# Rescheduling of the row-maximum and height-bias chain around attention block boundaries, with a moved output store

A Trainium2 kernel in raw Bass, reviewed for correctness before it was run.

## The reference

~~~python
import numpy as np
import jax
import jax.numpy as jnp
def _softmax(x, axis=-1):
    return jax.nn.softmax(x, axis=axis)
def _gelu(x):
    return jax.nn.gelu(x, approximate=True)
def _silu(x):
    return jax.nn.silu(x)
def _sigmoid(x):
    return jax.nn.sigmoid(x)
def _layernorm(x, axis=-1, eps=1e-5):
    m = jnp.mean(x, axis=axis, keepdims=True)
    v = jnp.var(x, axis=axis, keepdims=True)
    return (x - m) / jnp.sqrt(v + eps)
def _scatter_add(tgt, idx, src, axis=0):
    return tgt.at[idx].add(src)
def _segment_sum(src, seg, n):
    return jax.ops.segment_sum(src, seg, n)
kernel_name = 'mk_metaformer_d1_conv_nchw256_801570'
def setup_inputs(seed: int = 0):
    np.random.seed(seed)
    _w = jnp.asarray
    def _rec_inputs():
        import jax
        import jax.numpy as jnp
        _gk = jax.random.key(seed)
        x = -0.0005207 + 1.001 * jax.random.normal(jax.random.fold_in(_gk, 1), (2, 256, 64, 64), jnp.float32)
        return x
    x = _rec_inputs()
    def _L0_conv_setup():
        import jax, jax.numpy as jnp
        import numpy as np
        B, C, H, W = (2, 256, 64, 64)
        NUM_HEADS = 4
        DIM_HEAD_QK = 64
        DIM_HEAD_V = 64
        DIM_OUT_QK = NUM_HEADS * DIM_HEAD_QK
        DIM_OUT_V = NUM_HEADS * DIM_HEAD_V
        SCALE = DIM_HEAD_QK ** (-0.5)
        def rel_logits_1d(q, rel_k, permute):
            Bh, Hq, Wq, d = q.shape
            R = 2 * Wq - 1
            x = jnp.einsum('bhwd,rd->bhwr', q, rel_k)
            x = x.reshape(-1, Wq, R)
            x_pad = jnp.pad(x, ((0, 0), (0, 0), (0, 1))).reshape(x.shape[0], -1)
            x_pad = jnp.pad(x_pad, ((0, 0), (0, Wq - 1)))
            x_pad = x_pad.reshape(-1, Wq + 1, R)
            x = x_pad[:, :Wq, Wq - 1:]
            x = x.reshape(Bh, Hq, 1, Wq, Wq)
            x = jnp.broadcast_to(x, (Bh, Hq, Hq, Wq, Wq))
            return jnp.transpose(x, permute)
        def pos_embed_rel(q, height_rel, width_rel):
            Bh = q.shape[0]
            qr = q.reshape(Bh, H, W, -1)
            rel_w = rel_logits_1d(qr, width_rel, (0, 1, 3, 2, 4))
            qt = jnp.transpose(qr, (0, 2, 1, 3))
            rel_h = rel_logits_1d(qt, height_rel, (0, 3, 1, 4, 2))
            return (rel_h + rel_w).reshape(Bh, H * W, H * W)
        key = jax.random.key(seed)
        k1, k2, k3, k4 = jax.random.split(key, 4)
        x = jax.random.normal(k1, (B, C, H, W), dtype=jnp.float32)
        qkv_w = jax.random.normal(k2, (2 * DIM_OUT_QK + DIM_OUT_V, C), dtype=jnp.float32) * C ** (-0.5)
        height_rel = jax.random.normal(k3, (2 * H - 1, DIM_HEAD_QK), dtype=jnp.float32) * SCALE
        width_rel = jax.random.normal(k4, (2 * W - 1, DIM_HEAD_QK), dtype=jnp.float32) * SCALE
        return {'x': x, 'qkv_w': qkv_w, 'height_rel': height_rel, 'width_rel': width_rel}
    _L0_conv_all = _L0_conv_setup()
    _L0_conv_in = {k: v for k, v in _L0_conv_all.items() if k in ('qkv_w', 'height_rel', 'width_rel', )}
    del _L0_conv_all
    def _L0_ffn_setup():
        import math
        import jax, jax.numpy as jnp
        import numpy as np
        CAPACITY_FACTOR = 1.25
        key = jax.random.key(seed)
        ks = jax.random.split(key, 5)
        B, L, D, F, E = (8, 8192, 256, 1024, 8)
        h = jax.random.normal(ks[0], (B, L, D), dtype=jnp.float32)
        gate_w = jax.random.normal(ks[1], (D, E), dtype=jnp.float32) * 0.02
        gate_b = jnp.zeros((E,), dtype=jnp.float32)
        w1 = jax.random.normal(ks[2], (E, D, F), dtype=jnp.float32) * (1.0 / math.sqrt(D))
        b1 = jnp.zeros((E, F), dtype=jnp.float32)
        w2 = jax.random.normal(ks[3], (E, F, D), dtype=jnp.float32) * (1.0 / math.sqrt(F))
        b2 = jnp.zeros((E, D), dtype=jnp.float32)
        return {'h': h, 'gate_w': gate_w, 'gate_b': gate_b, 'w1': w1, 'b1': b1, 'w2': w2, 'b2': b2}
    _L0_ffn_all = _L0_ffn_setup()
    _L0_ffn_in = {k: v for k, v in _L0_ffn_all.items() if k in ('gate_w', 'gate_b', 'w1', 'b1', 'w2', 'b2', )}
    del _L0_ffn_all
    return {
        "x": x,
        "L0_conv_qkv_w": _L0_conv_in["qkv_w"],
        "L0_conv_height_rel": _L0_conv_in["height_rel"],
        "L0_conv_width_rel": _L0_conv_in["width_rel"],
        "L0_ffn_gate_w": _L0_ffn_in["gate_w"],
        "L0_ffn_gate_b": _L0_ffn_in["gate_b"],
        "L0_ffn_w1": _L0_ffn_in["w1"],
        "L0_ffn_b1": _L0_ffn_in["b1"],
        "L0_ffn_w2": _L0_ffn_in["w2"],
        "L0_ffn_b2": _L0_ffn_in["b2"],
    }
def reference(x, L0_conv_qkv_w, L0_conv_height_rel, L0_conv_width_rel, L0_ffn_gate_w, L0_ffn_gate_b, L0_ffn_w1, L0_ffn_b1, L0_ffn_w2, L0_ffn_b2):
    import jax
    import jax.numpy as jnp
    def _L0_conv_ref(x, qkv_w, height_rel, width_rel):
        import jax, jax.numpy as jnp
        import numpy as np
        B, C, H, W = (2, 256, 64, 64)
        NUM_HEADS = 4
        DIM_HEAD_QK = 64
        DIM_HEAD_V = 64
        DIM_OUT_QK = NUM_HEADS * DIM_HEAD_QK
        DIM_OUT_V = NUM_HEADS * DIM_HEAD_V
        SCALE = DIM_HEAD_QK ** (-0.5)
        def rel_logits_1d(q, rel_k, permute):
            Bh, Hq, Wq, d = q.shape
            R = 2 * Wq - 1
            x = jnp.einsum('bhwd,rd->bhwr', q, rel_k)
            x = x.reshape(-1, Wq, R)
            x_pad = jnp.pad(x, ((0, 0), (0, 0), (0, 1))).reshape(x.shape[0], -1)
            x_pad = jnp.pad(x_pad, ((0, 0), (0, Wq - 1)))
            x_pad = x_pad.reshape(-1, Wq + 1, R)
            x = x_pad[:, :Wq, Wq - 1:]
            x = x.reshape(Bh, Hq, 1, Wq, Wq)
            x = jnp.broadcast_to(x, (Bh, Hq, Hq, Wq, Wq))
            return jnp.transpose(x, permute)
        def pos_embed_rel(q, height_rel, width_rel):
            Bh = q.shape[0]
            qr = q.reshape(Bh, H, W, -1)
            rel_w = rel_logits_1d(qr, width_rel, (0, 1, 3, 2, 4))
            qt = jnp.transpose(qr, (0, 2, 1, 3))
            rel_h = rel_logits_1d(qt, height_rel, (0, 3, 1, 4, 2))
            return (rel_h + rel_w).reshape(Bh, H * W, H * W)
        qkv = jnp.einsum('bchw,oc->bohw', x, qkv_w)
        q, k, v = jnp.split(qkv, [DIM_OUT_QK, 2 * DIM_OUT_QK], axis=1)
        HW = H * W
        q = q.reshape(B * NUM_HEADS, DIM_HEAD_QK, HW).transpose(0, 2, 1)
        k = k.reshape(B * NUM_HEADS, DIM_HEAD_QK, HW)
        v = v.reshape(B * NUM_HEADS, DIM_HEAD_V, HW).transpose(0, 2, 1)
        attn = jnp.einsum('bnd,bdm->bnm', q, k) * SCALE + pos_embed_rel(q, height_rel, width_rel)
        attn = jax.nn.softmax(attn, axis=-1)
        out = jnp.einsum('bnm,bmd->bnd', attn, v)
        out = out.transpose(0, 2, 1).reshape(B, DIM_OUT_V, H, W)
        return out
    def _L0_ffn_ref(h, gate_w, gate_b, w1, b1, w2, b2):
        import math
        import jax, jax.numpy as jnp
        import numpy as np
        CAPACITY_FACTOR = 1.25
        B, L, D = h.shape
        E = gate_w.shape[1]
        T = B * L
        C = max(1, math.ceil(CAPACITY_FACTOR * T / E))
        x = h.reshape(T, D)
        logits = x @ gate_w + gate_b
        probs = jax.nn.softmax(logits, axis=-1)
        idx = jnp.argmax(probs, axis=-1)
        prb = jnp.take_along_axis(probs, idx[:, None], axis=1)[:, 0]
        one_hot = jax.nn.one_hot(idx, E, dtype=jnp.float32)
        pos = (jnp.cumsum(one_hot, axis=0) * one_hot).sum(-1).astype(jnp.int32) - 1
        kept = pos < C
        pos_safe = jnp.where(kept, pos, C)
        buf = jnp.zeros((E, C, D), dtype=h.dtype).at[idx, pos_safe].set(x, mode='drop')
        hmid = jax.nn.relu(jnp.einsum('ecd,edf->ecf', buf, w1) + b1[:, None, :])
        ybuf = jnp.einsum('ecf,efd->ecd', hmid, w2) + b2[:, None, :]
        pos_g = jnp.minimum(pos, C - 1)
        y_tok = ybuf[idx, pos_g] * (prb * kept)[:, None]
        y = y_tok.reshape(B, L, D)
        y = jnp.nan_to_num(y, nan=0.0, posinf=10000.0, neginf=-10000.0)
        return y
    def _gn(v, G=32, eps=1e-5):
        B_, C_, H_, W_ = v.shape
        g = v.reshape(B_, G, C_ // G, H_, W_)
        m = jnp.mean(g, axis=(2, 3, 4), keepdims=True)
        s = jnp.var(g, axis=(2, 3, 4), keepdims=True)
        return ((g - m) / jnp.sqrt(s + eps)).reshape(v.shape)
    def _ln_c(v, eps=1e-6):
        m = jnp.mean(v, axis=1, keepdims=True)
        s = jnp.var(v, axis=1, keepdims=True)
        return (v - m) / jnp.sqrt(s + eps)
    def _ln_t(v, eps=1e-5):
        m = jnp.mean(v, axis=-1, keepdims=True)
        s = jnp.var(v, axis=-1, keepdims=True)
        return (v - m) / jnp.sqrt(s + eps)
    def _to_tokens(v):
        B_, C_, H_, W_ = v.shape
        return v.reshape(B_, C_, H_ * W_).transpose(0, 2, 1)
    def _from_tokens(t, like):
        B_, C_, H_, W_ = like.shape
        return t.transpose(0, 2, 1).reshape(B_, C_, H_, W_)
    x = x + _L0_conv_ref(_ln_c(x), L0_conv_qkv_w, L0_conv_height_rel, L0_conv_width_rel)
    t = _to_tokens(x)
    t = t + _L0_ffn_ref(_ln_t(t), L0_ffn_gate_w, L0_ffn_gate_b, L0_ffn_w1, L0_ffn_b1, L0_ffn_w2, L0_ffn_b2)
    x = _from_tokens(t, x)
    return x
_drawn_inputs = setup_inputs
def setup_inputs(seed=0):
    import zlib
    import numpy as np
    out = dict(_drawn_inputs(seed))
    spreads = {'L0_ffn_gate_b': (0.0, 0.1), 'L0_ffn_b1': (0.0, 0.613), 'L0_ffn_b2': (0.0, 0.433)}
    factors = {}
    for name, (base, spread) in spreads.items():
        noise = np.random.default_rng([zlib.crc32(name.encode()), seed]).standard_normal(out[name].shape)
        drawn = base * np.exp(spread * noise) if base else spread * noise
        out[name] = jnp.asarray(drawn.astype(out[name].dtype))
    for name, factor in factors.items():
        out[name] = (out[name] * factor).astype(out[name].dtype)
    return out
~~~

## The kernel before

This version passed the check below.

Parts that the change does not touch are left out, as marked.

~~~python
import concourse.bass as bass
from concourse import mybir
from contextlib import ExitStack
F32 = mybir.dt.float32
F16 = mybir.dt.float16
I32 = mybir.dt.int32
U32 = mybir.dt.uint32
ALU = mybir.AluOpType
ACT = mybir.ActivationFunctionType
AX = mybir.AxisListType
P = 128
BATCH, C, SIDE = 2, 256, 64
TOK = SIDE * SIDE
HEADS, DH = 4, 64
KC = C // P
NT = TOK // P
QB = 512
NB = TOK // QB
SUB = QB // P
ROWS = QB // SIDE
UNITS = TOK // (2 * P)
NBUF = 4
VW = 2 * DH + 1
WIN = 2 * SIDE - 1
WINP = SIDE - 1 + P
EXPERTS, FF, CAP = 8, 1024, 1280
TT = BATCH * NT
ST = CAP // P
SLOTS = EXPERTS * CAP
KF = FF // P
NONE = 1 << 20
CHUNKS = [(0, 4), (4, 3), (7, 3)]
S16 = 16.0
QK = S16 * DH ** -0.5
SHIFT = 7.0
POOL_UNITS = UNITS // 4
VEC_UNITS = UNITS - POOL_UNITS
HALVES = 2 * UNITS
AHEAD = 8
U_CHAIN = 12
def halves_in(u, more, more2):
    if u < U_CHAIN:
        return [(1, AHEAD + 2 * u + i) for i in range(2)] if more else []
    return [(2, k) for k in {12: (), 13: (0, 1), 14: (2, 3, 4), 15: (5, 6, 7)}[u]] if more2 else []
def by_pool(u):
    return u % 4 == 3
def vec_index(u):
    return u - (u + 1) // 4
assert VEC_UNITS % 2 == 0
assert AHEAD + 2 * U_CHAIN == HALVES and UNITS == 16
SG = 8
NSG = NT // SG
NG4 = 4
START = 1
def wait_apart(eng, sem, count, passed):
    eng.wait_ge(sem, count)
    eng.sem_inc(passed, 1)
def attention_and_norm(nc, ctx, xt, whead, wv, hrt, wrt, onehots, ident_h, utri, iota_e, gate_w, gate_b, t_dram, xn_dram,
                       slot_tab, out):
    def sb(name, shape, dt):
        return ctx.enter_context(nc.sbuf_tensor(name, shape, dt))
    def sem(name):
        return ctx.enter_context(nc.semaphore(name))
    XN = sb("XN", [P, KC, TOK], F32)
    T = sb("T", [P, NT, C], F32)
    V = sb("V", [P, HEADS, NT, VW + 1], F16)
    VS = sb("VS", [P, NT, VW + 1], F16)
    QA = sb("QA", [P, TOK], F16)
    QBf = sb("QBf", [P, TOK], F16)
    QC = [sb(f"QC{i}", [P, TOK], F16) for i in range(2)]
    KA = sb("KA", [P, TOK], F16)
    KB = sb("KB", [P, TOK], F16)
    KCC = sb("KCC", [P, TOK], F16)
    PH = sb("PH", [P, NBUF, 2, QB], F16)
    PL = sb("PL", [P, NBUF, 2, QB], F16)
    PF = sb("PF", [P, 2, 2, QB], F32)
    PFP = sb("PFP", [P, 2, QB], F32)
    WH = sb("WH", [P, KC, 2 * DH], F32)
    WV = sb("WV", [P, KC, HEADS * DH], F32)
    RELH = sb("RELH", [DH, 2, WINP], F16)
    RELL = sb("RELL", [DH, 2, WINP], F16)
    G = sb("G", [P, SUB, SIDE], F32)
    G2 = sb("G2", [P, SUB, SIDE], F32)
    MROW = sb("MROW", [P, SUB], F32)
    MNEG = sb("MNEG", [P, SUB], F32)
    DIAG = sb("DIAG", [P, SUB, P], F16)
    IDH = sb("IDH", [P, P], F16)
    IDF = sb("IDF", [P, P], F32)
    ONEH = sb("ONEH", [P, P], F16)
    WB = sb("WB", [DH, 2, 2 * P], F16)
    QS = sb("QS", [DH, 2, QB], F16)
    PVS = sb("PVS", [P, SUB, VW], F32)
    PVR = sb("PVR", [P, SUB], F32)
    PVO = G2
    EPS6 = sb("EPS6", [P, 1], F32)
    EPS5 = sb("EPS5", [P, 1], F32)
    MV = sb("MV", [P, NT, 2], F32)
    RSTD = sb("RSTD", [P, NT], F32)
    RSTD2 = sb("RSTD2", [P, NT], F32)
    PLF = PL[:].rearrange("p a b n -> p (a b n)").bitcast(F32)
    XNT = QBf[:].bitcast(F32).rearrange("p (a c) -> p a c", a=2 * NG4)
    REL = PLF[0:DH, 0:2 * WINP].rearrange("p (a w) -> p a w", a=2)
    XTT = PLF[:, 2 * C:6 * C].rearrange("p (a c) -> p a c", a=4)
    STAT = PLF[:, 6 * C:6 * C + 6 * NT].rearrange("p (t s) -> p t s", s=6)
    GW = sb("GW", [P, KC, EXPERTS], F32)
    SP = ctx.enter_context(nc.psum_tensor("SP", [P, 4, 512], F32))
    MX = ctx.enter_context(nc.psum_tensor("MX", [P, 2, 512], F32))
    PV = ctx.enter_context(nc.psum_tensor("PV", [P, 2, 512], F32))
# ... lines 109 to 116 left out
    UT = sb("UT", [P, P], F32)
    ONE = sb("ONE", [P, P], F32)
    GB = sb("GB", [P, EXPERTS], F32)
    IE = sb("IE", [P, EXPERTS], F32)
    IDS = sb("IDS", [P, TT], I32)
    LG = sb("LG", [P, NT, EXPERTS], F32)
    CNT = sb("CNT", [P, EXPERTS], F32)
    ONES_T = sb("ONES_T", [P, NT], F32)
    SCAT = sb("SCAT", [P, NT], I32)
    IDW = sb("IDW", [P, NT, 2], I32)
    EMPTY = PH[:].rearrange("p a b n -> p (a b n)").bitcast(I32)[:, 0:2 * SLOTS // P]
    PFF = PF[:].rearrange("p a b n -> p (a b n)")
    EX, CA, OH, TOTS, POS = (PFF[:, i * NT * EXPERTS:(i + 1) * NT * EXPERTS].rearrange("p (t e) -> p t e", e=EXPERTS)
                             for i in range(5))
    CUM = PFF[:, 5 * NT * EXPERTS:6 * NT * EXPERTS].rearrange("p (e t) -> p e t", e=EXPERTS)
    RTAB = sb("RTAB", [P, 10, NT], F32)
    RNAMES = ("max", "sum", "prob", "code", "pos", "kept", "rel", "rel2", "slot", "w")
# ... lines 134 to 192 left out
    NCONST = 11
    with nc.Block() as block:
        @block.sync
        def _(sp):
            sp.dma_start(REL[:, 0, 0:WIN], hrt).then_inc(s_const, 16)
            sp.dma_start(REL[:, 1, 0:WIN], wrt).then_inc(s_const, 16)
            sp.dma_start(WV[:], wv.rearrange("(k p) n -> p k n", p=P)).then_inc(s_const, 16)
            sp.dma_start(KA[DH:P, :], onehots[0]).then_inc(s_const, 16)
            sp.dma_start(KB[DH:P, :], onehots[0]).then_inc(s_const, 16)
            sp.dma_start(KCC[DH:P, :], onehots[1]).then_inc(s_const, 16)
            sp.dma_start(IDF[:], ident_h).then_inc(s_const, 16)
            sp.dma_start(GW[:], gate_w.rearrange("(k p) e -> p k e", p=P)).then_inc(s_const, 16)
# ... lines 205 to 209 left out
            with sp.Fori(0, BATCH) as b:
                wait_apart(sp, s_td, START + b * 32, s_passed)
                sp.wait_ge(s_lge, START + b)
                sp.dma_start(T[:], xt[bass.ds(b, 1)].rearrange("o (t p) c -> p (o t) c", p=P)).then_inc(s_t, 16)
                with sp.Fori(0, HEADS) as h:
                    sp.wait_ge(s_qkl, START + (b * HEADS + h) * NB)
                    sp.dma_start(WH[:], whead[bass.ds(h, 1)].rearrange("o (k p) n -> p (o k) n", p=P)).then_inc(s_wh, 16)
                sp.wait_ge(s_out, START + (b + 1) * (HEADS * NB))
                sp.dma_start(t_dram[bass.ds(b * NT, NT)].rearrange("t p c -> p t c"), T[:]).then_inc(s_td, 16)
                sp.dma_start(out[bass.ds(b * NT, NT)].rearrange("t p c -> p t c"), T[:]).then_inc(s_td, 16)
                for g in range(NT // NG4):
                    sp.wait_ge(s_tn, (b * 2 + 1) * NT + (g + 1) * NG4)
                    half = XNT[:, (g % 2) * NG4:(g % 2 + 1) * NG4, :]
                    sp.dma_start(xn_dram[bass.ds(b * NT + g * NG4, NG4)].rearrange("t p c -> p t c"), half)\
                      .then_inc(s_xd[g % 2], 16)
            sp.wait_ge(s_td, START + BATCH * 32)
            sp.wait_ge(s_zero, 16)
            for i in range(2):
                sp.wait_ge(s_xd[i], START + BATCH * (NT // NG4 // 2) * 16)
        @block.gpsimd
        def _(pool):
            nc.gpsimd.memset(ONEH[:], 1.0)
            nc.gpsimd.memset(REL[:, :, WIN:WINP], 0.0)
            nc.gpsimd.memset(EPS6[:], 1e-6)
            nc.gpsimd.memset(EPS5[:], 1e-5)
# ... lines 235 to 243 left out
            with pool.Fori(0, BATCH) as b:
                def windows(h, n, j):
# ... lines 246 to 251 left out
                    nc.gpsimd.tensor_copy(QS[:, 0, :], QA[0:DH, bass.ds(j * QB, QB)])
                    nc.gpsimd.tensor_copy(QS[:, 1, :], QC[0][0:DH, bass.ds(j * QB, QB)]).then_inc(s_win, 1)
                def low_units(n, lo, hi):
                    for i in range(lo, hi):
                        wait_apart(pool, s_e, n * UNITS + 4 * i + 4 + NBUF, s_passed)
                        nc.gpsimd.tensor_tensor(PL[:, 3, :, :], PFP[:], PH[:, 3, :, :], ALU.subtract).then_inc(s_plp, 1)
                with pool.Fori(0, HEADS) as h:
# ... lines 259 to 266 left out
                for t in range(NT):
                    nc.gpsimd.indirect_dma_start(slot_tab, bass.IndirectOffsetOnAxis(ap=SCAT[:, t:t + 1], axis=0),
                                                 IDW[:, t, :], None, bounds_check=SLOTS - 1, oob_is_err=False)\
                      .then_inc(s_sc, 16)
                pool.wait_ge(s_sc, (b + 1) * (NT * 16))
                pool.sem_inc(s_scd, 1)
            pool.wait_ge(s_sc, TT * 16)
        @block.tensor
        def _(pe):
            mm = nc.tensor.matmul
            def cols(j, size=QB):
                return bass.ds(j * size, size)
            def scores(n, j, jq, u, buf_unit, halves=((), ())):
                bank = 2 * (buf_unit % 2)
                pe.wait_ge(s_e, n * UNITS + buf_unit + NBUF - 1)
                for i in range(2):
                    t = 2 * u + i
                    for d, k in halves[i]:
                        max_half(n + d, j + d, k)
                    out = SP[:, bank + i, :]
                    mm(out, KA[:, t * P:(t + 1) * P], QA[:, cols(jq)], start=True, stop=False)
                    mm(out, KB[:, t * P:(t + 1) * P], QBf[:, cols(jq)], start=False, stop=False)
                    last = mm(out, KCC[:, t * P:(t + 1) * P], QC[t // (NT // 2)][:, cols(jq)], start=False, stop=True)
                last.then_inc(s_s, 1)
            def add_values(n, u):
                if by_pool(u):
                    pe.wait_ge(s_plp, START + n * POOL_UNITS + u // 4 + 1)
                else:
                    pe.wait_ge(s_pl, n * VEC_UNITS + vec_index(u) + 1 + NBUF)
                if u == 0:
                    pe.wait_ge(s_pvs, START + n)
# ... lines 298 to 306 left out
                last.then_inc(s_pv, 1)
            def max_half(n, j, k):
                pe.wait_ge(s_mxr, n * HALVES + k + 1)
                if k == 0:
                    pe.wait_ge(s_rhl, START + n)
                mm(MX[:, k % 2, :], QA[:, bass.ds(j * QB + (k // 8) * P, P)], KA[:, (k % 8) * QB:(k % 8 + 1) * QB],
                   start=True, stop=True).then_inc(s_mx, 1)
            def height_by_token(n):
                pe.wait_ge(s_mxr, (n + 1) * HALVES + 2)
                pe.wait_ge(s_win, n + 1)
                for ns in range(SUB):
# ... lines 318 to 320 left out
                last.then_inc(s_rh, 1)
            def height_minus_max(n):
                pe.wait_ge(s_diag, START + n + 1)
                for ns in range(SUB):
# ... lines 325 to 341 left out
            with pe.Fori(0, BATCH) as b:
# ... lines 343 to 364 left out
                with pe.Fori(0, HEADS) as h:
                    hh = b * HEADS + h
                    pe.wait_ge(s_wh, (hh + 1) * 16)
                    wait_apart(pe, s_e, hh * (NB * UNITS) + NBUF, s_passed)
                    for c in range(NB):
                        pe.wait_ge(s_qkl, START + hh * NB + max(c - 3, 0))
# ... lines 371 to 375 left out
                    for g in range(NB):
                        wait_apart(pe, s_rwl, START + hh * NB + max(g - 3, 0), s_passed)
                        for w in range(ROWS):
# ... lines 379 to 382 left out
                            mm(out, hi, qh, start=(w == 0), stop=False, skip_group_check=True)
                            mm(out, lo, qh, start=False, stop=False, skip_group_check=True)
                            last = mm(out, hi, ql, start=False, stop=True, skip_group_check=True)
                        last.then_inc(s_rw, 1)
                    pe.wait_ge(s_rwl, START + (hh + 1) * NB)
                    n0 = hh * NB
                    pe.wait_ge(s_rhl, START + n0)
                    def max_pair(jj, k, banks):
                        for i in range(2):
                            last = mm(banks[:, i, :], QA[:, jj * QB + (k // 8) * P:jj * QB + (k // 8 + 1) * P],
                                      KA[:, (k % 8 + i) * QB:(k % 8 + i + 1) * QB], start=True, stop=True)
                        last.then_inc(s_mx, 2)
                    for k in range(0, HALVES, 2):
                        if k >= 6:
                            pe.wait_ge(s_mxr, n0 * HALVES + 2 + k - 4)
                        max_pair(0, k, pair_banks(k))
                    height_by_token(n0)
                    for k in range(0, AHEAD, 2):
                        if k == AHEAD - 2:
                            height_minus_max(n0)
                        if k >= 4:
                            pe.wait_ge(s_mxr, (n0 + 1) * HALVES + 2 + k - 2)
                        max_pair(1, k, ahead_banks(k))
                    pe.wait_ge(s_dup, hh + 1)
                    pe.wait_ge(s_rhl, START + n0 + 1)
                    scores(n0, 0, 0, 0, 0)
                    pe.wait_ge(s_mxr, (n0 + 1) * HALVES + 2 + AHEAD)
                    scores(n0, 0, 0, 1, 1)
                    def block_of(n, j, more, more2):
                        for u in range(UNITS):
                            now = halves_in(u, more, more2)
                            inner = ([], []) if u == U_CHAIN + 1 else (now[0:1], now[1:2])
                            if u == U_CHAIN and more:
                                height_by_token(n + 1)
                            if u < UNITS - 2:
                                scores(n, j, j, u + 2, u + 2, inner)
                            elif more:
                                if u == UNITS - 2:
                                    pe.wait_ge(s_rhl, START + n + 2)
                                scores(n, j, j + 1, u + 2 - UNITS, u + 2, inner)
                            for d, k in now[len(inner[0] + inner[1]):]:
                                max_half(n + d, j + d, k)
                            if u == U_CHAIN and more:
                                height_minus_max(n + 1)
                            add_values(n, u)
                    with pe.Fori(0, NB - 2) as j:
                        block_of(n0 + j, j, True, True)
                    block_of(n0 + NB - 2, NB - 2, True, False)
                    block_of(n0 + NB - 1, NB - 1, False, False)
                def logits(t):
                    pe.wait_ge(s_te, START + (b * 2 + 1) * NT + t + 1)
                    for k in range(KC):
                        last = mm(MX[:, 0, t * EXPERTS:(t + 1) * EXPERTS], XTT[:, t % 4, k * P:(k + 1) * P], GW[:, k, :],
                                  start=(k == 0), stop=(k == KC - 1))
                    last.then_inc(s_lg, 1)
# ... lines 438 to 445 left out
                mm(SP[:, 0, 0:NT * EXPERTS], UT[:], oh, start=True, stop=True)
                mm(SP[:, 1, 0:NT * EXPERTS], ONE[:], oh, start=True, stop=True).then_inc(s_cnt, 1)
        @block.scalar
        def _(act):
            A = nc.scalar.activation
            def exp_unit(n, buf_unit):
                w = n * UNITS + buf_unit
                act.wait_ge(s_s, w + 1)
                act.wait_ge(s_pv, w + 1)
                if by_pool(buf_unit):
                    wait_apart(act, s_plp, START + n * POOL_UNITS + buf_unit // 4, s_passed)
                    pf = PFP[:]
                else:
                    act.wait_ge(s_pl, n * VEC_UNITS + vec_index(buf_unit) + NBUF - 1)
                    pf = PF[:, vec_index(buf_unit) % 2, :, :]
                src = SP[:, 2 * (buf_unit % 2):2 * (buf_unit % 2) + 2, :]
                A(PH[:, buf_unit % NBUF, :, :], src, ACT.Exp, scale=1.0 / (S16 * S16))
                A(pf, src, ACT.Exp, scale=1.0 / (S16 * S16)).then_inc(s_e, 1)
            def height_high(n, j):
                wait_apart(act, s_r, START + n + 1, s_passed)
                for i in range(2):
                    last = A(QC[i][DH:DH + 32, bass.ds(j * QB, QB)], MX[32 * i:32 * i + 32, 1, :], ACT.Copy)
                last.then_inc(s_rhh, 1)
            def diagonal(n):
                act.wait_ge(s_rel, 3)
                act.wait_ge(s_r, START + n)
# ... lines 472 to 480 left out
            with act.Fori(0, BATCH) as b:
                def root(phase, g):
                    act.wait_ge(s_mv, (b * 2 + phase) * NSG + g + 1)
                    A(RSTD[:, g * SG:(g + 1) * SG], MV[:, g * SG:(g + 1) * SG, 1], ACT.Sqrt,
                      bias=(EPS5 if phase else EPS6)[:]).then_inc(s_ts, 1)
                root(0, 0)
                root(0, 1)
# ... lines 488 to 493 left out
                for t in range(NT):
                    if t % SG == 0 and 0 < t < NT - SG:
                        root(0, t // SG + 1)
                    act.wait_ge(s_tx, b * (2 * NT) + t + 1)
                    A(XN[:, :, t * P:(t + 1) * P], SP[:, t % 4, 0:C].rearrange("p (k n) -> p k n", k=KC), ACT.Copy).then_inc(s_te, 1)
                    if t % 2 and t >= 5:
                        value_high((t - 5) // 2)
                value_high(NT // 2 - 2)
                value_high(NT // 2 - 1)
                with act.Fori(0, HEADS) as h:
                    hh = b * HEADS + h
                    for c in range(NB):
                        col = slice(c * QB, (c + 1) * QB)
                        act.wait_ge(s_qk, hh * NB + c + 1)
                        A(QA[0:DH, col], SP[0:DH, c % 4, :], ACT.Copy, scale=S16)
                        A(KA[0:DH, col], SP[DH:P, c % 4, :], ACT.Copy, scale=QK).then_inc(s_qkh, 1)
                    for g in range(NB):
                        act.wait_ge(s_rw, hh * NB + g + 1)
                        A(QA[DH:P, :].rearrange("p (h w) -> p w h", w=SIDE)[:, g * ROWS:(g + 1) * ROWS, :],
                          SP[0:DH, g % 4, :].rearrange("p (w h) -> p w h", w=ROWS), ACT.Copy).then_inc(s_rwh, 1)
                    n0 = hh * NB
                    A(VS[:, :, 0:VW], V[:, bass.ds(h, 1), :, 0:VW].rearrange("p o t v -> p (o t) v"), ACT.Copy)
                    for i in range(2):
                        wait_apart(act, s_xd[i], START + b * (NT // NG4 // 2 * 16), s_passed)
                    A(QBf[0:DH, :], QA[0:DH, :], ACT.Copy)
                    A(KCC[0:DH, :], KA[0:DH, :], ACT.Copy)
                    wait_apart(act, s_qkl, START + (hh + 1) * NB, s_passed)
                    A(QC[1][0:DH, :], QC[0][0:DH, :], ACT.Copy).then_inc(s_dup, 1)
                    diagonal(n0)
                    height_high(n0, 0)
                    exp_unit(n0, 0)
                    exp_unit(n0, 1)
                    def block_of(n, j, more):
                        for u in range(UNITS):
                            if u == U_CHAIN and more:
                                diagonal(n + 1)
                            if u < UNITS - 2 or more:
                                exp_unit(n, u + 2)
                            if u == U_CHAIN and more:
                                height_high(n + 1, j + 1)
                        act.wait_ge(s_pv, (n + 1) * UNITS + NBUF)
                        act.wait_ge(s_out, START + n)
                        for i in range(2):
                            last = A(PVS[:, 2 * i:2 * i + 2, :], PV[:, i, 0:2 * VW].rearrange("p (s v) -> p s v", s=2), ACT.Copy)
                        last.then_inc(s_pvs, 1)
                    with act.Fori(0, NB - 1) as j:
                        block_of(n0 + j, j, True)
                    block_of(n0 + NB - 1, NB - 1, False)
                root(1, 0)
                root(1, 1)
                for t in range(NT):
                    if t % SG == 0 and 0 < t < NT - SG:
                        root(1, t // SG + 1)
                    act.wait_ge(s_tx, b * (2 * NT) + NT + t + 1)
                    act.wait_ge(s_lg, START + b * NT + max(t - 3, 0))
                    A(XTT[:, t % 4, :], SP[:, t % 4, 0:C], ACT.Copy).then_inc(s_te, 1)
                act.wait_ge(s_sh, b + 1)
                A(EX[:], LG[:], ACT.Exp).then_inc(s_ex, 1)
        @block.vector
        def _(dve):
            def low_unit(n, buf_unit):
                if by_pool(buf_unit):
                    return
                dve.wait_ge(s_e, n * UNITS + buf_unit + 1 + NBUF)
                nc.vector.tensor_tensor(PL[:, buf_unit % NBUF, :, :], PF[:, vec_index(buf_unit) % 2, :, :], PH[:, buf_unit % NBUF, :, :],
                                        ALU.subtract).then_inc(s_pl, 1)
            def reduce_half(n, k):
                dve.wait_ge(s_mx, n * HALVES + k + 1)
                nc.vector.tensor_reduce(G[:, k // 8, (k % 8) * 8:(k % 8 + 1) * 8],
                                        MX[:, k % 2, :].rearrange("p (h w) -> p h w", w=SIDE), AX.X, ALU.max).then_inc(s_mxr, 1)
            def row_maximum(n):
                dve.wait_ge(s_rh, n + 1)
                rh = MX[:, 0, 0:SUB * (SIDE + 1)].rearrange("p (s w) -> p s w", s=SUB)
                dve.wait_ge(s_mxr, (n + 1) * HALVES + 2)
                nc.vector.scalar_tensor_tensor(G2[0:64], rh[0:64, :, 1:SIDE + 1], S16, G[0:64], ALU.mult, ALU.add)
                nc.vector.scalar_tensor_tensor(G2[64:P], rh[64:P, :, 0:SIDE], S16, G[64:P], ALU.mult, ALU.add).then_inc(s_g2, 1)
# ... lines 570 to 573 left out
                nc.vector.tensor_scalar(MNEG[:], MROW[:], -1.0 / S16, S16 * SHIFT, ALU.mult, ALU.add).then_inc(s_mneg, 1)
            def height_low(n, j):
                col = bass.ds(j * QB, QB)
                dve.wait_ge(s_rhh, n + 1)
                for i in range(2):
                    last = nc.vector.tensor_tensor(QC[i][DH + 32:P, col], MX[32 * i:32 * i + 32, 1, :], QC[i][DH:DH + 32, col],
                                                   ALU.subtract)
                last.then_inc(s_rhl, 1)
            dve.wait_ge(s_rel, 1)
            nc.vector.tensor_tensor(RELL[:], REL[:], RELH[:], ALU.subtract).then_inc(s_rel, 1)
            with dve.Fori(0, BATCH) as b:
# ... lines 585 to 625 left out
                with dve.Fori(0, HEADS) as h:
                    hh = b * HEADS + h
                    for c in range(NB):
                        col = slice(c * QB, (c + 1) * QB)
                        dve.wait_ge(s_qkh, hh * NB + c + 1)
                        nc.vector.scalar_tensor_tensor(QC[0][0:DH, col], SP[0:DH, c % 4, :], S16, QA[0:DH, col], ALU.mult,
                                                       ALU.subtract)
                        nc.vector.scalar_tensor_tensor(KB[0:DH, col], SP[DH:P, c % 4, :], QK, KA[0:DH, col], ALU.mult,
                                                       ALU.subtract).then_inc(s_qkl, 1)
                    for g in range(NB):
                        def wide(t):
                            return t[DH:P, :].rearrange("p (h w) -> p w h", w=SIDE)[:, g * ROWS:(g + 1) * ROWS, :]
                        dve.wait_ge(s_rwh, hh * NB + g + 1)
                        nc.vector.tensor_tensor(wide(QBf), SP[0:DH, g % 4, :].rearrange("p (w h) -> p w h", w=ROWS), wide(QA),
                                                ALU.subtract).then_inc(s_rwl, 1)
                    n0 = hh * NB
                    def reduce_pair(n, k, banks):
                        dve.wait_ge(s_mx, n * HALVES + k + 2)
                        nc.vector.tensor_reduce(G[:, k // 8, (k % 8) * 8:(k % 8 + 2) * 8],
                                                banks.rearrange("p a (h w) -> p (a h) w", w=SIDE), AX.X, ALU.max).then_inc(s_mxr, 2)
                    for k in range(0, HALVES, 2):
                        reduce_pair(n0, k, pair_banks(k))
                    row_maximum(n0)
                    for k in range(0, AHEAD, 2):
                        if k == AHEAD - 2:
                            height_low(n0, 0)
                        reduce_pair(n0 + 1, k, ahead_banks(k))
                    low_unit(n0, 0)
                    def attention_out(n, j):
                        dve.wait_ge(s_pvs, START + n + 1)
                        nc.vector.reciprocal(PVR[:], PVS[:, :, DH]).then_inc(s_pvr, 1)
                        nc.vector.tensor_tensor(PVO[:], PVS[:, :, 0:DH], PVS[:, :, DH + 1:VW], ALU.add).then_inc(s_pvo, 1)
                        dve.wait_ge(s_pvr, n + 1)
                        dve.wait_ge(s_pvo, n + 1)
                        for ns in range(SUB):
                            res = T[:, bass.ds(j * SUB + ns, 1), bass.ds(h * DH, DH)].rearrange("p o d -> p (o d)")
                            last = nc.vector.scalar_tensor_tensor(res, PVO[:, ns, :], PVR[:, ns:ns + 1], res, ALU.mult, ALU.add)
                        last.then_inc(s_out, 1)
                    def block_of(n, j, more, more2, out):
                        for u in range(UNITS):
                            now = halves_in(u, more, more2)
                            early = 0 if u == U_CHAIN + 1 else 2
                            for d, k in now[:early]:
                                reduce_half(n + d, k)
                            if u == U_CHAIN and more:
                                row_maximum(n + 1)
                            if u < UNITS - 1 or more:
                                low_unit(n, u + 1)
                            for d, k in now[early:]:
                                reduce_half(n + d, k)
                            if u == U_CHAIN and more:
                                height_low(n + 1, j + 1)
                            if u == 2 and out:
                                attention_out(n - 1, j - 1)
                    block_of(n0, 0, True, True, False)
                    with dve.Fori(1, NB - 2) as j:
                        block_of(n0 + j, j, True, True, True)
                    block_of(n0 + NB - 2, NB - 2, True, False, True)
                    block_of(n0 + NB - 1, NB - 1, False, False, True)
                    attention_out(n0 + NB - 1, NB - 1)
                dve.wait_ge(s_out, START + (b + 1) * (HEADS * NB))
                token_norm(1, lambda t: None)
                dve.wait_ge(s_lg, START + (b + 1) * NT)
                nc.vector.tensor_copy(LG[:].rearrange("p t e -> p (t e)"), MX[:, 0, 0:NT * EXPERTS]).then_inc(s_lge, 1)
                steps = [0]
                NSTEPS = 18
# ... lines 692 to 699 left out
                V_ = nc.vector
# ... lines 701 to 733 left out
def build(nc, xt, whead, wv, hrt, wrt, onehots, ident, utri, iota_e, gate_w, gate_b, w1, b1, w2, b2, out):
    t_dram = nc.dram_tensor("t_dram", [TT, P, C], F32, kind="Internal").ap()
    xn_dram = nc.dram_tensor("xn_dram", [TT, P, C], F32, kind="Internal").ap()
    slot_tab = nc.dram_tensor("slot_tab", [SLOTS, 2], I32, kind="Internal").ap()
# ... lines 738 to 742 left out
def experts(nc, ctx, ident, w1, b1, w2, b2, xn_dram, t_dram, slot_tab, out):
    XS, WS, HS = 16.0, 256.0, 16.0
    NY = 5
    NPC = 8
    PIECE = KC * FF // NPC
    FMAX = 3.4028234663852886e38
    NCH = len(CHUNKS)
    HU = NCH * KF
    SPLIT_AT = {(3 * q) // 2: q for q in range(2 * NPC)}
    TURN_AT = {0: 0, 2: 1, 4: 2, 6: 3, 8: 4, 16: 5, 18: 6, 20: 7, 22: 8}
    LAST_TURN = ST - 1
    POOL_PIECES = (1, 4, 7, 10, 13)
    VEC_PIECES = tuple(q for q in range(2 * NPC) if q not in POOL_PIECES)
    NVP, NPP = len(VEC_PIECES), len(POOL_PIECES)
    VEC_W1, POOL_W1 = (len([q for q in pieces if q < NPC]) for pieces in (VEC_PIECES, POOL_PIECES))
    assert len(TURN_AT) == ST - 1 and max(SPLIT_AT) < HU
    def sb(name, shape, dt):
        return ctx.enter_context(nc.sbuf_tensor(name, shape, dt))
    def sem(name):
        return ctx.enter_context(nc.semaphore(name))
    ID = sb("ID", [P, P], F32)
    SLOT = sb("SLOT", [P, SLOTS // P, 2], I32)
    FROM = sb("FROM", [P, SLOTS // P], I32)
    XC = sb("XC", [P, 2, ST], I32)
    TC = sb("TC", [P, ST], I32)
    OC = sb("OC", [P, ST], I32)
    XG = sb("XG", [P, ST, C], F32)
    TG = sb("TG", [P, ST, C], F32)
    XTH = sb("XTH", [P, 2, KC, CAP], F16)
    XTL = sb("XTL", [P, 2, KC, CAP], F16)
# ... lines 773 to 779 left out
    HH = sb("HH", [P, NCH, KF, 512], F16)
    HL = sb("HL", [P, NCH, KF, 512], F16)
    HF = sb("HF", [P, 2, 512], F32)
    YT = sb("YT", [P, C], F32)
    YP_ = sb("YP_", [P, C], F32)
    YN_ = sb("YN_", [P, C], F32)
    MP = sb("MP", [P, C], I32)
    MN = sb("MN", [P, C], I32)
    LIM = sb("LIM", [P, 2, C], F32)
    YS = sb("YS", [P, NY, C], F32)
    OS = sb("OS", [P, NY, C], F32)
    PS = ctx.enter_context(nc.psum_tensor("PS", [P, 8, 512], F32))
    TRP, HP, YP = PS[:, 0:2, :], PS[:, 2:5, :], PS[:, 5:8, :]
# ... lines 793 to 822 left out
    with nc.Block() as block:
# ... lines 824 to 834 left out
        def _(sp):
# ... lines 836 to 838 left out
            def load_w1(m):
                sp.dma_start(W1F[:].rearrange("p (k f) -> p k f", k=KC),
                             w1[bass.ds(m, 1)].rearrange("o (k p) f -> p (o k) f", p=P)).then_inc(s_w1, 16)
            def load_w2(m):
                sp.dma_start(W2F[:].rearrange("p (k c) -> p k c", k=KF),
                             w2[bass.ds(m, 1)].rearrange("o (k p) c -> p (o k) c", p=P)).then_inc(s_w2, 16)
            load_w1(0)
            load_w2(0)
# ... lines 847 to 860 left out
        def _(pool):
# ... lines 862 to 864 left out
            def split_low(m, par, q):
                wait_apart(pool, s_wh, m * (2 * NPC) + q + 1, s_passed)
                src, lo, hi = piece(par, q)
                nc.gpsimd.tensor_scalar(src, src, WS, None, ALU.mult).then_inc(s_ws, 1)
                wait_apart(pool, s_ws, m * NPP + POOL_PIECES.index(q) + 1, s_passed)
                nc.gpsimd.tensor_tensor(lo, src, hi, ALU.subtract).then_inc(s_wlp, 1)
            def take_index(m, par):
                nc.gpsimd.tensor_copy(XC[:, par, :], FROM[:, bass.ds(m * ST, ST)]).then_inc(s_xc, 1)
                wait_apart(pool, s_xc, m + 1, s_passed)
            def gather(m, par, s):
# ... lines 875 to 880 left out
            def finish(m, s):
# ... lines 882 to 887 left out
                nc.gpsimd.indirect_dma_start(rows_out, bass.IndirectOffsetOnAxis(ap=OC[:, s:s + 1], axis=0), OS[:, s % NY, :],
                                             None, bounds_check=TT * P - 1, oob_is_err=False).then_inc(s_od[s % NY], 16)
            nc.gpsimd.memset(LIM[:, 0], 10000.0)
            nc.gpsimd.memset(LIM[:, 1], -10000.0).then_inc(s_lim, 1)
# ... lines 892 to 898 left out
            for s in range(ST):
                gather(1, 1, s)
            def body(m, par, more, more2):
                def split(q):
                    if more:
# ... lines 904 to 908 left out
                nc.gpsimd.tensor_copy(TC[:], FROM[:, bass.ds(m * ST, ST)])
                nc.gpsimd.tensor_copy(OC[:], SLOT[:, bass.ds(m * ST, ST), 0]).then_inc(s_oc, 1)
                if more2:
                    wait_apart(pool, s_xt, (m + 1) * ST + ST, s_passed)
# ... lines 913 to 936 left out
        def _(pe):
# ... lines 938 to 945 left out
            def turn(mt, s):
# ... lines 947 to 950 left out
                last.then_inc(s_xt, 1)
            def body(m, par, more, more2):
                pe.wait_ge(s_wl, START + (m + 1) * NVP)
                pe.wait_ge(s_wlp, START + (m + 1) * NPP)
# ... lines 955 to 997 left out
        def _(act):
            A = nc.scalar.activation
            def split_high(m, par, q):
                act.wait_ge(s_w1 if q < NPC else s_w2, (m + 1) * 16)
                act.wait_ge(s_y, m * ST)
                src, _, hi = piece(par, q)
                A(hi, src, ACT.Copy, scale=WS).then_inc(s_wh, 1)
            def turned(mt, par, s):
                act.wait_ge(s_xt, mt * ST + s + 1 + ST)
                A(XTH[:, par, :, s * P:(s + 1) * P], TRP[:, s % 2, 0:C].rearrange("p (k n) -> p k n", k=KC), ACT.Copy,
                  scale=XS).then_inc(s_xh, 1)
            def body(m, par, more, more2):
                for c in range(NCH):
                    t0, nt = CHUNKS[c]
# ... lines 1012 to 1035 left out
        def _(dve):
            V_ = nc.vector
# ... lines 1038 to 1043 left out
            def turned(mt, par, s):
                dve.wait_ge(s_xh, mt * ST + s + 1)
                V_.scalar_tensor_tensor(XTL[:, par, :, s * P:(s + 1) * P], TRP[:, s % 2, 0:C].rearrange("p (k n) -> p k n", k=KC),
                                        XS, XTH[:, par, :, s * P:(s + 1) * P], ALU.mult, ALU.subtract).then_inc(s_xl, 1)
            def body(m, par, more, more2):
                def low(c):
                    t0, nt = CHUNKS[c]
# ... lines 1051 to 1059 left out
                def rows(c):
                    t0, nt = CHUNKS[c]
                    for s in range(t0, t0 + nt):
# ... lines 1063 to 1072 left out
                        V_.tensor_scalar(MP[:], YP_[:], FMAX, None, ALU.is_gt)
                        V_.tensor_scalar(MN[:], YN_[:], -FMAX, None, ALU.is_lt).then_inc(s_y3, 1)
                        wait_apart(dve, s_y3, n + 1, s_passed)
                        V_.copy_predicated(YP_[:], MP[:], LIM[:, 0])
# ... lines 1077 to 1088 left out
            dve.wait_ge(s_idx, 16)
            V_.tensor_scalar(FROM[:], SLOT[:, :, 0], TT * P - 1, None, ALU.min).then_inc(s_from, 1)
            for q in range(2 * NPC):
                split_low(0, 0, q)
# ... lines 1093 to 1097 left out
def kernel(**inputs):
# ... lines 1099 to 1108 left out
    arrays = {
# ... lines 1110 to 1117 left out
        "iota_e": np.tile(np.arange(EXPERTS, 0, -1, dtype=np.float32), (P, 1)),
# ... lines 1119 to 1126 left out
    for name, a in arrays.items():
        a = np.ascontiguousarray(a)
        feeds["in_" + name] = a
        args.append(nc.dram_tensor("in_" + name, a.shape, mybir.dt.from_np(a.dtype), kind="ExternalInput").ap())
    out = nc.dram_tensor("out_dram", (TT, P, C), F32, kind="ExternalOutput").ap()
# ... lines 1132 to 1136 left out
~~~

## The change

The change shortens the stall where one 512-query block hands over to the next. Six instead of eight row-maximum halves are computed ahead; the displaced halves become third halves at units 6 and 10. The height chain is spread over units 12 and 13 behind the score and exp work. The first score unit of the next block starts its two query-key products before the height rows are ready and waits only ahead of the third product. The store of T to `out` is issued after the normalised-token stores, so those go out sooner.

~~~diff
--- before.py
+++ after.py
@@ -35,20 +35,21 @@
 SHIFT = 7.0
 POOL_UNITS = UNITS // 4
 VEC_UNITS = UNITS - POOL_UNITS
 HALVES = 2 * UNITS
-AHEAD = 8
+AHEAD = 6
 U_CHAIN = 12
 def halves_in(u, more, more2):
     if u < U_CHAIN:
-        return [(1, AHEAD + 2 * u + i) for i in range(2)] if more else []
-    return [(2, k) for k in {12: (), 13: (0, 1), 14: (2, 3, 4), 15: (5, 6, 7)}[u]] if more2 else []
+        first = AHEAD + 2 * u + (u > 6) + (u > 10)
+        return [(1, first + i) for i in range(3 if u in (6, 10) else 2)] if more else []
+    return [(2, k) for k in {12: (), 13: (), 14: (0, 1, 2, 3), 15: (4, 5)}[u]] if more2 else []
 def by_pool(u):
     return u % 4 == 3
 def vec_index(u):
     return u - (u + 1) // 4
 assert VEC_UNITS % 2 == 0
-assert AHEAD + 2 * U_CHAIN == HALVES and UNITS == 16
+assert AHEAD + 2 * U_CHAIN + 2 == HALVES and UNITS == 16
 SG = 8
 NSG = NT // SG
 NG4 = 4
 START = 1
@@ -215,14 +216,14 @@
                     sp.wait_ge(s_qkl, START + (b * HEADS + h) * NB)
                     sp.dma_start(WH[:], whead[bass.ds(h, 1)].rearrange("o (k p) n -> p (o k) n", p=P)).then_inc(s_wh, 16)
                 sp.wait_ge(s_out, START + (b + 1) * (HEADS * NB))
                 sp.dma_start(t_dram[bass.ds(b * NT, NT)].rearrange("t p c -> p t c"), T[:]).then_inc(s_td, 16)
-                sp.dma_start(out[bass.ds(b * NT, NT)].rearrange("t p c -> p t c"), T[:]).then_inc(s_td, 16)
                 for g in range(NT // NG4):
                     sp.wait_ge(s_tn, (b * 2 + 1) * NT + (g + 1) * NG4)
                     half = XNT[:, (g % 2) * NG4:(g % 2 + 1) * NG4, :]
                     sp.dma_start(xn_dram[bass.ds(b * NT + g * NG4, NG4)].rearrange("t p c -> p t c"), half)\
                       .then_inc(s_xd[g % 2], 16)
+                sp.dma_start(out[bass.ds(b * NT, NT)].rearrange("t p c -> p t c"), T[:]).then_inc(s_td, 16)
             sp.wait_ge(s_td, START + BATCH * 32)
             sp.wait_ge(s_zero, 16)
             for i in range(2):
                 sp.wait_ge(s_xd[i], START + BATCH * (NT // NG4 // 2) * 16)
@@ -275,10 +276,21 @@
         def _(pe):
             mm = nc.tensor.matmul
             def cols(j, size=QB):
                 return bass.ds(j * size, size)
-            def scores(n, j, jq, u, buf_unit, halves=((), ())):
+            def scores(n, j, jq, u, buf_unit, halves=((), ()), height=None):
                 bank = 2 * (buf_unit % 2)
+                if height:
+                    pe.wait_ge(s_e, n * UNITS + buf_unit + NBUF - 1)
+                    for t in (0, 1):
+                        out = SP[:, bank + t, :]
+                        mm(out, KA[:, t * P:(t + 1) * P], QA[:, cols(jq)], start=True, stop=False)
+                        mm(out, KB[:, t * P:(t + 1) * P], QBf[:, cols(jq)], start=False, stop=False)
+                    height()
+                    for t in (0, 1):
+                        last = mm(SP[:, bank + t, :], KCC[:, t * P:(t + 1) * P], QC[0][:, cols(jq)], start=False, stop=True)
+                    last.then_inc(s_s, 1)
+                    return
                 pe.wait_ge(s_e, n * UNITS + buf_unit + NBUF - 1)
                 for i in range(2):
                     t = 2 * u + i
                     for d, k in halves[i]:
@@ -396,34 +408,35 @@
                         if k >= 6:
                             pe.wait_ge(s_mxr, n0 * HALVES + 2 + k - 4)
                         max_pair(0, k, pair_banks(k))
                     height_by_token(n0)
-                    for k in range(0, AHEAD, 2):
-                        if k == AHEAD - 2:
-                            height_minus_max(n0)
-                        if k >= 4:
-                            pe.wait_ge(s_mxr, (n0 + 1) * HALVES + 2 + k - 2)
+                    for k in range(0, 4, 2):
                         max_pair(1, k, ahead_banks(k))
+                    height_minus_max(n0)
+                    pe.wait_ge(s_mxr, (n0 + 1) * HALVES + 2 + 2)
+                    def first_height():
+                        pe.wait_ge(s_rhl, START + n0 + 1)
                     pe.wait_ge(s_dup, hh + 1)
-                    pe.wait_ge(s_rhl, START + n0 + 1)
-                    scores(n0, 0, 0, 0, 0)
-                    pe.wait_ge(s_mxr, (n0 + 1) * HALVES + 2 + AHEAD)
+                    scores(n0, 0, 0, 0, 0, height=first_height)
+                    pe.wait_ge(s_mxr, (n0 + 1) * HALVES + 2 + 4)
+                    for k in range(4, AHEAD):
+                        max_half(n0 + 1, 1, k)
                     scores(n0, 0, 0, 1, 1)
                     def block_of(n, j, more, more2):
                         for u in range(UNITS):
                             now = halves_in(u, more, more2)
-                            inner = ([], []) if u == U_CHAIN + 1 else (now[0:1], now[1:2])
-                            if u == U_CHAIN and more:
-                                height_by_token(n + 1)
+                            inner = ([], []) if u == U_CHAIN + 2 else (now[0:1], now[1:2])
                             if u < UNITS - 2:
                                 scores(n, j, j, u + 2, u + 2, inner)
                             elif more:
-                                if u == UNITS - 2:
+                                def next_height():
                                     pe.wait_ge(s_rhl, START + n + 2)
-                                scores(n, j, j + 1, u + 2 - UNITS, u + 2, inner)
+                                scores(n, j, j + 1, u + 2 - UNITS, u + 2, inner, next_height if u == UNITS - 2 else None)
                             for d, k in now[len(inner[0] + inner[1]):]:
                                 max_half(n + d, j + d, k)
                             if u == U_CHAIN and more:
+                                height_by_token(n + 1)
+                            if u == U_CHAIN + 1 and more:
                                 height_minus_max(n + 1)
                             add_values(n, u)
                     with pe.Fori(0, NB - 2) as j:
                         block_of(n0 + j, j, True, True)
@@ -524,13 +537,13 @@
                     exp_unit(n0, 0)
                     exp_unit(n0, 1)
                     def block_of(n, j, more):
                         for u in range(UNITS):
-                            if u == U_CHAIN and more:
-                                diagonal(n + 1)
                             if u < UNITS - 2 or more:
                                 exp_unit(n, u + 2)
                             if u == U_CHAIN and more:
+                                diagonal(n + 1)
+                            if u == U_CHAIN + 1 and more:
                                 height_high(n + 1, j + 1)
                         act.wait_ge(s_pv, (n + 1) * UNITS + NBUF)
                         act.wait_ge(s_out, START + n)
                         for i in range(2):
@@ -645,12 +658,13 @@
                                                 banks.rearrange("p a (h w) -> p (a h) w", w=SIDE), AX.X, ALU.max).then_inc(s_mxr, 2)
                     for k in range(0, HALVES, 2):
                         reduce_pair(n0, k, pair_banks(k))
                     row_maximum(n0)
-                    for k in range(0, AHEAD, 2):
-                        if k == AHEAD - 2:
-                            height_low(n0, 0)
+                    for k in range(0, 4, 2):
                         reduce_pair(n0 + 1, k, ahead_banks(k))
+                    height_low(n0, 0)
+                    for k in range(4, AHEAD):
+                        reduce_half(n0 + 1, k)
                     low_unit(n0, 0)
                     def attention_out(n, j):
                         dve.wait_ge(s_pvs, START + n + 1)
                         nc.vector.reciprocal(PVR[:], PVS[:, :, DH]).then_inc(s_pvr, 1)
@@ -663,18 +677,18 @@
                         last.then_inc(s_out, 1)
                     def block_of(n, j, more, more2, out):
                         for u in range(UNITS):
                             now = halves_in(u, more, more2)
-                            early = 0 if u == U_CHAIN + 1 else 2
+                            early = 0 if u == U_CHAIN + 2 else 2
                             for d, k in now[:early]:
                                 reduce_half(n + d, k)
                             if u == U_CHAIN and more:
                                 row_maximum(n + 1)
                             if u < UNITS - 1 or more:
                                 low_unit(n, u + 1)
                             for d, k in now[early:]:
                                 reduce_half(n + d, k)
-                            if u == U_CHAIN and more:
+                            if u == U_CHAIN + 1 and more:
                                 height_low(n + 1, j + 1)
                             if u == 2 and out:
                                 attention_out(n - 1, j - 1)
                     block_of(n0, 0, True, True, False)
~~~

## The check

The check is the build for the chip, then a run in the instruction-level simulator with its race detector on. The run must end, and the outputs must be finite and agree with the reference within bounds. The ways it can end:

A. it passes
B. a data race: two accesses to the same memory (SBUF, PSUM or DRAM) that nothing orders, a PSUM bank conflict among them
C. a semaphore race: a wait that different increments can meet, or an increment or clear that is not ordered with a wait and can change what the wait sees
D. deadlock or hang: instructions wait on each other for ever, whether the build finds the cycle, the simulator stops, or the run times out
E. NaN or inf turns up in an output or on the way
F. wrong values: finite, but they differ from the reference by more than the check allows
G. a read of memory that was never written or still holds another tile's data, or an access out of bounds
H. the build refuses the kernel: no space, an operand or instruction that the hardware rules do not allow, or a check of the builder such as low-precision accumulation
I. the chip stops the program with an error

## The review, before the run

**Half numbering.** With `AHEAD = 6`, `halves_in` gives 6–17 for u=0..5, 18–20 at u=6, 21–26 for u=7..9, 27–29 at u=10 and 30, 31 at u=11. Halves 0–3 of block n+2 come at u=14 and 4, 5 at u=15. Each of the 32 occurs once and in order. At u=6 and u=10 the third half follows `scores` on PE and `low_unit` on DVE. That `low_unit` is unit 7 or 11, which belongs to the pool and returns at once. PE and DVE agree on order.

**MX banks.** `max_half` waits for `s_mxr >= n*HALVES + k + 1`. The other `+ 2` waits imply a starting value of 2, so half k-2 has been reduced before its bank is rewritten. `height_by_token(n+1)` at u=12 waits for `(n+2)*HALVES + 2`, which DVE reaches at u=11. Bank 1 is read by `height_high`, then `height_low`. Half 0 of n+2 waits for `s_rhl >= START + n + 2`, which follows both readers.

**Cycle search, units 12–15.**
- PE u=12: scores 14 needs exp 12; `height_by_token`; values 12 needs low 12 from DVE u=11.
- DVE u=12: `row_maximum` needs `s_rh`, then low 13.
- ACT u=12: exp 14 needs scores 14, values through 10 and vector low index 9 (unit 12). `diagonal` then needs the maximum from DVE.
- PE u=13: scores 15 needs exp 13; `height_minus_max` needs `s_diag`.
- ACT u=13: exp 15 needs scores 15, values through 11 and pool unit 11; then `height_high`.
- DVE u=13: low 14, then `height_low`.
- PE u=14: the first two products need exp 14; the third waits for `s_rhl`. Halves 0–3 follow and DVE reduces them at u=14.
- ACT u=14: exp 16 needs values through 12, already issued.

No edge points backward. Unit 15 on the pool feeds none of the height chain. In the last two blocks `more` and `more2` gate all engines alike.

**Split score unit.** `bank` is 0 for buffer units 0 and 16. The `s_e` wait gives exps through unit 14, so SP banks 0 and 1 are free. Two accumulation groups are open, but in different banks; the Trainium skill's PSUM page makes the zero region one bank by quadrant, so neither start clears the other. The third product adds with `start=False, stop=True`. Tiles 0 and 1 use `QC[0]`, matching `t // (NT // 2)`. The dropped `halves` argument is empty at u=14. `s_s` rises once, on the last matmul.

**Head start.** This deserves the least trust, because `ahead_banks` is not shown. The old waits freed pair k-4 before pair k, so two pair buffers alternate. The old scores 0 ran while pair 6 could be unreduced, so pairs 2 and 6 cannot share SP 0–1. New scores 0 waits for `+ 2 + 2` (pair 0 reduced), and scores 1 comes after `+ 2 + 4` (pairs 0 and 2 reduced). That covers any mapping the old version allowed.

Halves 4 and 5 write MX after `first_height` has waited for `s_rhl`. DVE runs pairs 0 and 2, `height_low`, halves 4 and 5, then low 0. That matches PE, and ACT waits for nothing later. `s_dup` still precedes all reads of QBf, KCC and QC by the scores.

**Other buffers.** G is overwritten at u=14, after `row_maximum` at u=12 on the same engine and its wait for `s_g2`, which covers the reads of G. The G2/PVO alias is used at u=2 and u=12, with DVE's own waits between the uses. DIAG is guarded by `s_r`. QC columns for j+1 are written before `s_rhl`.

**Moved store.** T is loaded again only after `s_td >= START + b*32`, which counts both stores. The final wait remains `START + BATCH*32`. T was already being read by DMA while the second normalisation ran, so the later store adds no writer. The XNT stores keep their `s_tn` waits and `s_xd` counts.

**Numerics and build.** Each bank's product order is unchanged. There are no new buffers, dtypes or shapes, and both asserts hold (6+24+2=32). No uninitialised read appears.

Chances: A 88%, B 4%, C 2%, D 3%, E 0.5%, F 1%, G 0.5%, H 1%, I 0%.
Forecast: A.

## The result

The version passed the check.

## Which parts matter

Each of these was run through the same check:

- the change without its part at lines 39 to 44 (from `AHEAD = 8`) of the kernel before: was refused by the build ("AssertionError:  /   line 50, in <module>: assert AHEAD + 2 * U_CHAIN + 2 == HALVES and UNITS == 16")
- the change without its part at lines 50 to 225 (from `assert AHEAD + 2 * U_CHAIN == HALVES and UNITS == 16`) of the kernel before: was refused by the build ("AssertionError:  /   line 51, in <module>: assert AHEAD + 2 * U_CHAIN == HALVES and UNITS == 16")

## Why

The run decides the outcome: this version passed. The two runs with a part left out were both refused by the asserts on the half count (8+24+2 is 34, and 6+24 is 30, against 32). They show that the asserts guard the number of halves. They say nothing about the schedule, which the code has to explain.

**Half numbering.** `first = AHEAD + 2 * u + (u > 6) + (u > 10)` gives 18–20 at u=6, 21–26 for u=7 to 9, 27–29 at u=10 and 30–31 at u=11. With 0–5 done ahead, each half occurs once and in order. The assert counts halves but does not check their order. With `(u >= 6)` half 18 would be skipped. PE would wait for `s_mxr` before half 20 while DVE waited for `s_mx` before reducing half 19, and both would stall (not run).

**The chain over units 12 and 13.**
- At u=12 PE issues scores 14 and then `height_by_token`. DVE runs `row_maximum`. ACT runs exp 14 and then `diagonal`.
- At u=13 PE issues scores 15 and then `height_minus_max`. ACT runs exp 15 and then `height_high`. DVE runs low 14 and then `height_low`.
- At u=14 PE first waits for `s_rhl` between the second and third products; where half 0 follows, `max_half` repeats that wait, which is then already met.
- The score and exp work stands ahead of each chain step, and in the printed lines each wait is met by a step already passed. In particular `add_values` 14 needs low 14, which stands before `height_low` on DVE.

**u=14 and the ignored argument.** The `height` path of `scores` never uses `halves`. This is safe because `inner` is empty at `U_CHAIN + 2`. Had PE kept `U_CHAIN + 1`, halves 0 and 1 of the block after next would never be issued. PE would wait in `max_half` 2 for half 0 to be reduced, while DVE waited for half 0 to be written (not run).

**u=15.** Half 4 needs half 2 reduced, and half 5 needs half 3. DVE reduces both at u=14. Scores 17 needs exp 15, which ACT issues at u=13.

**Two open groups.** Tiles 0 and 1 accumulate in `SP[:, bank + t, :]`, so each has its own bank. The Trainium skill's page "PSUM — Partial Sum Buffer" makes a starting matmul clear the written bits of one bank in the quadrants it writes, so neither start disturbs the other. In a shared bank the second start would clear the first tile's bits in every quadrant it writes, even where the columns differ. Only the last matmul increments `s_s`, so ACT cannot read a partial sum.

**Early products.** They read KA, QA, KB and QBf, none of which the printed lines of the height chain write. The rows that `height_high` and `height_low` write lie in QC; of the three products only the third reads them, after `s_rhl`.

**Start of a head.** The old wait for `s_rhl` before scores 0 implied that pairs 0, 2 and 4 were reduced, since DVE ran `height_low` after them. The new code writes SP before that wait, so it adds `pe.wait_ge(s_mxr, (n0 + 1) * HALVES + 2 + 2)`, which means pair 0 is reduced. If pair 0 lies in SP banks 0 and 1, leaving this line out would let PE write banks DVE may still be reading (not run). Halves 4 and 5 go to MX after `first_height`, when the height rows have been read.

**Moved store.** The reload of T waits for `s_td` at `START + b * 32`, which counts both stores. The last wait, `START + BATCH * 32`, holds the end of SP's part of this block until `out` has landed.

**Not settled.** No run removes a single wait, so which are strictly needed is not shown. `ahead_banks`, `pair_banks` and part of the pool's `windows` are among the lines left out. Any gain in time is not shown.

## On a chip

The pass does not show the time gained, nor that chip timing matches the simulator's; the code rests on semaphore waits for the order of SP and MX, and the PSUM page named above says that two engines on one bank and quadrant at once raise an error there. PL is a difference of two Exp results, and the Trainium skill's "ScalarE: Activation LUTs" page measures exp off by up to 165 ULP on trn2 for inputs in [1,2); the change does not alter that computation. Agreement with the reference on a chip is not run.

## The review in hindsight

The forecast was right. The deciding step was the search over the hand-over, engine by engine, in the order in which each issues its work. It ended with "No edge points backward", after placing `height_low` behind low 14 and exp 15 behind scores 15.

The head start was handled well too. With `ahead_banks` left out, the review worked out from the old waits which pairs could share SP banks 0 and 1. It then showed that the new `+ 2 + 2` and `+ 2 + 4` waits cover every mapping allowed by the old version in which two pair buffers alternate, as it took the old waits to mean. It also noticed that "The dropped `halves` argument is empty at u=14", the one place where the new branch could have lost work.

One real gap: the section is headed "units 12–15", but its list stops at u=14. In that section u=15 gets only the remark about the pool, although PE issues halves 4 and 5 and scores 17 there. The printed code closes it: half 4 needs half 2, half 5 needs half 3, and DVE reduces both at u=14. The `s_win` wait in `height_by_token` was not mentioned either. It now comes later in PE's order than before, so in the steady loop it asks nothing sooner of the pool.

## What to carry to other kernels

When work is moved between units of a software pipeline, list each engine's issue order around the hand-over and check that every wait is met by something already issued. When an old wait is moved later, ask what else it was guarding, such as a bank that must be drained, and look for the line that now guards it. When a new branch ignores an argument, check that every call reaching it passes that argument empty. An assert on a total, like the two that refused the runs with a part left out, checks the count and not the order.
